# A change to a kernel

A Trainium2 kernel in Tile. Each change is traced through the code before it is run; then its result is given, and at the end why.

## The inputs

From the reference program:

~~~python
kernel_name = 'mk_cond_resid_d4_seqx_r4_c06ce8'
~~~

The reference program's inputs, by name, type and shape:

~~~text
x: float32 [32, 256, 256]
cond_1024: float32 [32, 256]
L0_cond_W_z: float32 [256, 256]
L0_cond_U_z: float32 [256, 256]
L0_cond_C_z: float32 [256, 256]
L0_cond_b_z: float32 [256]
L0_cond_W_r: float32 [256, 256]
L0_cond_U_r: float32 [256, 256]
L0_cond_C_r: float32 [256, 256]
L0_cond_b_r: float32 [256]
L0_cond_W: float32 [256, 256]
L0_cond_U: float32 [256, 256]
L0_cond_C: float32 [256, 256]
L0_cond_b: float32 [256]
L1_cond_W: float32 [256, 512]
L1_cond_b: float32 [256]
L1_cond_alpha: float32 [256]
L2_cond_W_f: float32 [256, 256]
L2_cond_b_f: float32 [256]
L2_cond_W_i: float32 [256, 256]
L2_cond_b_i: float32 [256]
L2_cond_W_h: float32 [256, 256]
L2_cond_b_h: float32 [256]
L3_cond_base_up: float32 [256, 256]
L3_cond_base_down: float32 [256, 256]
L3_cond_ln_gamma: float32 [256]
L3_cond_ln_beta: float32 [256]
L3_cond_W1: float32 [256, 256]
L3_cond_bias1: float32 [256]
L3_cond_W2: float32 [256, 8192]
L3_cond_bias2: float32 [8192]
~~~

## The kernel

This version passes the check below.

~~~python
from contextlib import ExitStack
import concourse.bass as bass
import concourse.tile as tile
from concourse import mybir
from concourse.masks import make_identity
from concourse._compat import with_exitstack
FP = mybir.dt.float32
BF = mybir.dt.bfloat16
AF = mybir.ActivationFunctionType
ALU = mybir.AluOpType
AX = mybir.AxisListType
PSUM = bass.MemoryType.PSUM
P = 128
B = 32
T = 256
D = 256
NC = D // P
TB = 8
Q = 4
SQ = P // Q
S = D // Q
NB = T // TB
R = 8
GB = 4
NG = B // GB
CT = 32
CB = 8
NH = T // CT
NW_H = 6
EPS = 1e-8
VECS = ["l1_alpha", "b_f", "b_i", "b_c", "gamma", "beta", "bias1"]
@with_exitstack
def kernel_body(ctx: ExitStack, tc: tile.TileContext, a, out: bass.AP):
    nc = tc.nc
    const = ctx.enter_context(tc.tile_pool(name="const", bufs=1))
    big = ctx.enter_context(tc.tile_pool(name="big", bufs=1))
    def load_w(pool, name):
        w = pool.tile([P, NC, D], FP, name=f"w_{name}", tag=f"w_{name}")
        nc.sync.dma_start(out=w, in_=a[name].rearrange("(k p) e -> p k e", p=P))
        return w
    ident = const.tile([P, P], FP, name="ident")
    make_identity(nc, ident)
    anew = const.tile([P, NC, T], FP, name="anew")
    eps_ln = const.tile([P, 1], FP, name="eps_ln")
    eps_log = const.tile([P, 1], FP, name="eps_log")
    eps_sq = const.tile([P, 1], FP, name="eps_sq")
    condT = const.tile([P, NC, B], FP, name="condT")
    vecs = const.tile([P, len(VECS), NC], FP, name="vecs")
    def flat(x):
        return x.rearrange("p c b -> p (c b)")
    def vec(name, c):
        i = VECS.index(name)
        return vecs[:, i, c : c + 1]
    X2 = big.tile([P, NC, B, T], FP, name="X2")
    hyT = const.tile([P, NC, B], FP, name="hyT")
    dram = ctx.enter_context(tc.tile_pool(name="dram", bufs=1, space=bass.MemoryType.DRAM))
    w_ada = dram.tile([B, R * 4 * D], FP, name="w_ada")
    adapted = [dram.tile([GB, P, 2, NC * D], FP, name=f"adapted_{g}") for g in range(NG)]
    waiting = [dram.tile([P, 3, NC, NW_H, CB * CT], FP, name=f"gates_{q}") for q in range(B // CB)]
    w_f, w_i, w_n = (
        big.tile([P, NC, D], FP, name=f"w_{name}", tag=f"w_{name}")
        for name in ("W_f", "W_i", "W_c")
    )
    gu = ctx.enter_context(tc.tile_pool(name="gate_units", bufs=2))
    def load_gate_weights(w, name):
        nc.sync.dma_start(out=w, in_=a[name].rearrange("(k p) e -> p k e", p=P))
    def gate_product(ps, w, e, k, rows, h0, h1):
        nc.tensor.matmul(
            ps[:, 0 : (h1 - h0) * (rows.stop - rows.start) * CT].rearrange(
                "p (h b t) -> p h b t", h=h1 - h0, t=CT
            ),
            w[:, k, e * P : (e + 1) * P],
            X2[:, k, rows, h0 * CT : h1 * CT].rearrange("p b (h t) -> p h b t", t=CT),
            start=(k == 0),
            stop=(k == NC - 1),
        )
    def gate_unit(h, q, e, banks):
        t = {}
        def multiply(name, w, k):
            gate_product(banks[name], w, e, k, slice(q * CB, (q + 1) * CB), h, h + 1)
        def unit_tile(name):
            t[name] = gu.tile([P, CB * CT], FP, name=f"gate_{name}", tag=f"gate_{name}")
            return t[name]
        def sigmoid(name):
            nc.scalar.activation(
                unit_tile(name), banks[name], AF.Sigmoid, bias=vec("b_" + name, e)
            )
        def add_up():
            nc.vector.tensor_add(unit_tile("s"), t["f"], t["i"])
        def guard():
            nc.vector.scalar_tensor_tensor(
                unit_tile("g"), t["s"], EPS, t["f"], ALU.mult, ALU.add
            )
        def store(name):
            nc.sync.dma_start(out=waiting[q][:, "gsi".index(name), e, h], in_=t[name])
        return multiply, sigmoid, add_up, guard, store
    gi = ctx.enter_context(tc.tile_pool(name="gates_in", bufs=1))
    gated = {}
    def fetch(g, i):
        name = "gsi"[i]
        pool, bufs = (gp, 2) if i == 2 and g % 3 else (gi, 1)
        tile_ = gated[name, g] = pool.tile(
            [P, NC, NH, GB * CT], FP, name=f"in_{name}", tag=f"in_{name}", bufs=bufs
        )
        q, half = divmod(g, CB // GB)
        cols = slice(half * GB * CT, (half + 1) * GB * CT)
        for e in range(NC):
            nc.sync.dma_start(out=tile_[:, e, 0:NW_H], in_=waiting[q][:, i, e, :, cols])
    with ExitStack() as rec:
        rw = rec.enter_context(tc.tile_pool(name="rec_w", bufs=1))
        xp = rec.enter_context(tc.tile_pool(name="rec_x", bufs=3))
        sp = rec.enter_context(tc.tile_pool(name="rec_s", bufs=6))
        ax = rec.enter_context(tc.tile_pool(name="aux", bufs=2))
        pa = rec.enter_context(tc.tile_pool(name="rec_pa", bufs=2, space=PSUM))
        px = rec.enter_context(tc.tile_pool(name="aux_ps", bufs=1, space=PSUM))
        U0, U1 = 2, 8
        U1_0 = 2
        CH = 256
        NW = R * 4 * D // (Q * CH)
        def four_banks(name):
            return px.tile([P, Q, 512], FP, name=name, tag="px")
        pg = px.tile([P, 2, CB * CT], FP, name="pg", tag="pg")
        def chunk_tile(name):
            return ax.tile([P, NC, Q, CH], FP, name=name, tag="w2")
        def weights(name, g):
            w = rw.tile([P, NC, Q, g * S], FP, name=f"w_{name}", tag=f"w_{name}")
            return w, a[name].rearrange("(k p) j n -> p k j n", p=P)
        def load_wq(name, g):
            w, src = weights(name, g)
            nc.sync.dma_start(out=w, in_=src)
            return w
        xTs = {}
        def load_x(i):
            xTs[i] = xp.tile([P, NC, TB, B], FP, name=f"xT_{i}", tag="xT")
            nc.sync.dma_start(out=xTs[i], in_=a["xT"][:, i])
        transfers, products, moves, additions, sigmoids, sums = ({} for _ in range(6))
        def at(when, t, f, *args):
            when.setdefault(t, []).append((f, args))
        v, v2 = (rw.tile([P, Q, CH], FP, name=name) for name in ("v", "v2"))
        part, parts = (rw.tile([P, Q, CH], BF, name=name) for name in ("part", "parts"))
        def cast(dst, src, half):
            hs = slice(2 * half, 2 * half + 2)
            nc.vector.tensor_copy(dst[:, hs], src[:, hs])
        def rest(i, half):
            hs = slice(2 * half, 2 * half + 2)
            nc.vector.scalar_tensor_tensor(
                v2[:, hs], part[:, hs], masks[i], (v2 if i else v)[:, hs], ALU.mult, ALU.add
            )
        with tc.manual_schedule():
            nc.scalar.preload_act_table_set("sqrt_and_others")
            row = rw.tile([P, Q, CH], FP, name="row")
            nc.vector.memset(row, 0.0)
            first = rw.tile([P, B], FP, name="first")
            nc.gpsimd.memset(first, 0.0)
            nc.gpsimd.memset(first[0:1], 1.0)
            nc.gpsimd.memset(eps_ln, 1e-5)
            def load_row(src):
                nc.sync.dma_start(
                    out=row[0:1].rearrange("p j n -> p (j n)"), in_=src.partition_broadcast(1)
                )
            cond = rw.tile([B, D], FP, name="cond")
            nc.sync.dma_start(out=cond, in_=a["cond"])
            nc.sync.dma_start(out=condT, in_=a["condT"].rearrange("(k p) b -> p k b", p=P))
            nc.sync.dma_start(out=vecs, in_=a["vecs"])
            load_row(a["bias_rows"])
            w_c = chunk_tile("w_c")[:, :, :, 0 : 3 * S]
            for k in range(NC):
                nc.sync.dma_start(
                    out=w_c[:, k], in_=a["C_rzh"][k * P : (k + 1) * P]
                )
            w_1 = load_w(rw, "W1")
            load_x(0)
            w_x = load_wq("W_rzh", 3)
            w_urz = load_wq("U_rz", 2)
            w_uh = load_wq("U_h", 1)
            w_1z = load_wq("l1_Wz", 1)
            w_1h = load_wq("l1_Wh", 1)
            load_x(1)
            down = load_w(rw, "base_down")
            up = load_w(rw, "base_upT")
            masks = []
            for s in range(1, 3):
                mask = rw.tile([P, 1], FP, name=f"mask_{s}")
                nc.gpsimd.memset(mask, -1.0)
                nc.gpsimd.memset(mask[0 : s * B], 0.0)
                masks.append(mask)
            eye3f = rw.tile([P, B], FP, name="eye3f")
            for s in range(1, 3):
                nc.gpsimd.tensor_add(
                    eye3f,
                    ident[:, 0:B] if s == 1 else eye3f,
                    ident[:, s * B : (s + 1) * B],
                )
            eye3 = rw.tile([P, B], BF, name="eye3")
            nc.gpsimd.tensor_copy(eye3, eye3f)
            mu = rw.tile([B, 1], FP, name="mu")
            nc.vector.tensor_reduce(mu, cond, AX.X, ALU.add)
            nc.vector.tensor_scalar(mu, mu, 1.0 / D, None, ALU.mult)
            xc = rw.tile([B, D], FP, name="xc")
            nc.vector.tensor_scalar(xc, cond, mu, None, ALU.subtract)
            sq = rw.tile([B, D], FP, name="sq")
            nc.vector.tensor_mul(sq, xc, xc)
            var = rw.tile([B, 1], FP, name="var")
            nc.vector.tensor_reduce(var, sq, AX.X, ALU.add)
            sd = rw.tile([B, 1], FP, name="sd")
            nc.scalar.activation(sd, var, AF.Sqrt, bias=eps_ln[:B], scale=1.0 / D)
            nc.scalar.preload_act_table_set("gelu_and_others")
            rs = rw.tile([B, 1], FP, name="rs")
            nc.vector.reciprocal(rs, sd)
            nc.vector.tensor_scalar(xc, xc, rs, None, ALU.mult)
            leak = rw.tile([P, NC], FP, name="leak")
            i = VECS.index("l1_alpha")
            nc.gpsimd.tensor_scalar(leak, vecs[:, i], -1.0, 1.0, ALU.mult, ALU.add)
            def rows_into(ps, j0):
                for s in range(Q):
                    nc.tensor.matmul(
                        ps[s * B : (s + 1) * B],
                        first,
                        row[:, j0 : j0 + 2].rearrange("p j n -> p (j n)"),
                        start=True,
                        stop=False,
                        skip_group_check=True,
                        tile_position=(0, s * B),
                    )
            ahead = four_banks("ahead")
            halves = [ahead[:, half] for half in range(2)]
            for half in range(2):
                rows_into(halves[half], 2 * half)
            pt, ph = (
                ahead[:, bank, 0 : NC * B].rearrange("p (c b) -> p c b", b=B) for bank in (2, 3)
            )
            for k in range(NC):
                if k == 1:
                    for e in range(NC):
                        nc.tensor.transpose(pt[:, e], xc[:, e * P : (e + 1) * P], ident[:B, :B])
                for half, pv in enumerate(halves):
                    hs = slice(2 * half, 2 * half + 2)
                    for s in range(Q):
                        nc.tensor.matmul(
                            pv[s * B : (s + 1) * B].rearrange("p (j n) -> p j n", j=2)[
                                :, :, 0 : 3 * S
                            ],
                            condT[:, k, :],
                            w_c[:, k, hs, :],
                            start=False,
                            stop=False,
                            skip_group_check=True,
                            tile_position=(0, s * B),
                        )
            cT = rw.tile([P, NC, B], FP, name="cT")
            for k in range(NC):
                nc.vector.tensor_scalar(
                    cT[:, k], pt[:, k], vec("gamma", k), vec("beta", k), ALU.mult, ALU.add
                )
            for half, pv in enumerate(halves):
                hs = slice(2 * half, 2 * half + 2)
                nc.vector.tensor_copy(v[:, hs].rearrange("p j n -> p (j n)"), pv)
            cast(part, v, 0)
            cast(part, v, 1)
            rest(0, 0)
            for e in range(NC):
                for k in range(NC):
                    nc.tensor.matmul(
                        ph[:, e],
                        w_1[:, k, e * P : (e + 1) * P],
                        cT[:, k, :],
                        start=(k == 0),
                        stop=(k == NC - 1),
                    )
            for e in range(NC):
                nc.scalar.activation(hyT[:, e, :], ph[:, e], AF.Gelu, bias=vec("bias1", e))
            nc.scalar.preload_act_table_set("sigmoid_and_others")
        for t, (f, *args) in (
            (1, (rest, 0, 1)),
            (2, (cast, part, v2, 0)),
            (3, (cast, part, v2, 1)),
            (4, (rest, 1, 0)),
            (5, (rest, 1, 1)),
            (6, (cast, parts, v2, 0)),
            (6, (cast, parts, v2, 1)),
        ):
            at(additions, t, f, *args)
        def piece(first, add, *args):
            t = max(first, piece.next)
            at(additions, t, add, *args)
            piece.next = t + 1
            return t
        piece.next = 0
        def ada_weights(n, t):
            c0 = n * Q * CH
            tiles = {}
            def load(k, half):
                if k == half == 0:
                    tiles["w2"] = chunk_tile("w2")
                hs = slice(2 * half, 2 * half + 2)
                at_col = c0 + 2 * half * CH
                nc.sync.dma_start(
                    out=tiles["w2"][:, k, hs],
                    in_=a["W2"][:, k, at_col : at_col + 2 * CH].rearrange(
                        "p (j n) -> p j n", j=2
                    ),
                )
            def load_bias():
                b2 = tiles["b2"] = ax.tile([P, CH], FP, name="b2", tag="b2")
                for j in range(Q):
                    nc.sync.dma_start(
                        out=b2[j * B : (j + 1) * B],
                        in_=a["bias2"][c0 + j * CH : c0 + (j + 1) * CH].partition_broadcast(B),
                    )
            def multiply(k):
                if k == 0:
                    tiles["pw"] = four_banks("pw")[:, 0, 0:CH]
                for j in range(Q):
                    done = nc.tensor.matmul(
                        tiles["pw"][j * B : (j + 1) * B],
                        hyT[:, k, :],
                        tiles["w2"][:, k, j, :],
                        start=(k == 0),
                        stop=(k == NC - 1),
                        skip_group_check=True,
                        tile_position=(0, j * B),
                    )
                return done
            def move():
                wn = tiles["wn"] = ax.tile([P, CH], FP, name="wn", tag="wn")
                nc.scalar.copy(wn, tiles["pw"])
            def add(half):
                wn, hs = tiles["wn"], bass.ts(half, CH // 2)
                return nc.gpsimd.tensor_add(wn[:, hs], wn[:, hs], tiles["b2"][:, hs])
            def store():
                for j in range(Q):
                    nc.sync.dma_start(
                        out=w_ada[:, c0 + j * CH : c0 + (j + 1) * CH],
                        in_=tiles["wn"][j * B : (j + 1) * B],
                    )
            for k in range(NC):
                for half in range(2):
                    at(transfers, t - 5 + 2 * k + half, load, k, half)
            at(transfers, t - 2, load_bias)
            for k in range(NC):
                at(products, t + k, multiply, k)
            at(moves, t + 2, move)
            for half in range(2):
                at(additions, t + 2 + half, add, half)
            at(transfers, t + 4, store)
        A1, B1, A2, B2 = range(4)
        CUTS = [slice(c * D // 5, (c + 1) * D // 5) for c in range(5)]
        wbs = {}
        def ada_rows(g):
            wb = wbs[g] = ax.tile([P, 4, D], FP, name="wb", tag="wb")
            for j in range(GB):
                nc.sync.dma_start(
                    out=wb[j * SQ : j * SQ + R],
                    in_=w_ada[g * GB + j].rearrange("(r s d) -> r s d", s=4, d=D),
                )
        def ada_matrix(g, m, c, t):
            left, right, base = ((A2, B2, down), (B1, A1, up))[m]
            pw = four_banks("pw")[:, :, 0:D]
            ws = {}
            def multiply():
                for j in range(GB):
                    rows = slice(j * SQ, j * SQ + R)
                    nc.tensor.matmul(
                        pw[:, j],
                        wbs[g][rows, left, c * P : (c + 1) * P],
                        wbs[g][rows, right, :],
                        start=True,
                        stop=True,
                        tile_position=(j * SQ, 0),
                    )
            def add(cut):
                if cut.start == 0:
                    ws[g] = ax.tile([P, GB, D], FP, name="wm", tag="wm")
                nc.vector.tensor_add(
                    ws[g][:, :, cut],
                    pw[:, :, cut],
                    base[:, c, cut].unsqueeze(1).to_broadcast([P, GB, cut.stop - cut.start]),
                )
            def store(j):
                nc.sync.dma_start(
                    out=adapted[g][j, :, m, c * D : (c + 1) * D], in_=ws[g][:, j]
                )
            at(products, t, multiply)
            for cut in CUTS:
                done = piece(t + 1, add, cut)
            for j in range(GB):
                at(transfers, done + 1 + j // 2, store, j)
            return done
        t = 5
        for n in range(NW):
            ada_weights(n, t)
            t += 4
        t += 4
        for g in range(NG):
            at(transfers, t - 3 if g == 0 else t - 8, ada_rows, g)
            for m in range(2):
                for c in range(NC):
                    t = 1 + ada_matrix(g, m, c, t)
        for i, (w, name) in enumerate(((w_f, "W_f"), (w_i, "W_i"), (w_n, "W_c"))):
            at(transfers, 26 + 2 * i, load_gate_weights, w, name)
        free = [t for t in range(CT + 3, T) if t not in products]
        free = sorted(free + list(range(T - 24, T - 4, 2)))
        for h in range(NW_H):
            for q in range(B // CB):
                for e in range(NC):
                    while free[0] < (h + 1) * CT + 3:
                        free.pop(0)
                    multiply, sigmoid, add_up, guard, store = gate_unit(
                        h, q, e, {"f": pg[:, 0], "i": pg[:, 1]}
                    )
                    for name, w in (("f", w_f), ("i", w_i)):
                        for k in range(NC):
                            t = free.pop(0)
                            at(products, t, multiply, name, w, k)
                        at(sigmoids, t, sigmoid, name)
                    at(sums, t + 1, add_up)
                    at(sums, t + 2, guard)
                    for n, name in enumerate("isg"):
                        at(transfers, t + 2 + n // 2 + (n == 2), store, name)
        assert max(*transfers, *products, *moves, *additions, *sums) <= T
        def due(when, t):
            return [f(*args) for f, args in when.get(t, ())]
        def product(ps, cols, hT, w):
            for k in range(NC):
                for j in range(Q):
                    last = nc.tensor.matmul(
                        ps[j * B : (j + 1) * B, cols],
                        hT[:, k, :],
                        w[:, k, j, :],
                        start=False,
                        stop=False,
                        skip_group_check=True,
                        tile_position=(0, j * B),
                    )
            return last
        def after(later, earlier):
            tc.add_manual_dep(
                later.ins,
                earlier.ins.name,
                mybir.DependencyInfo(mybir.DependencyClass.Sync, mybir.DependencyReason.DATA),
                reason="a wait taken early",
            )
        def begin(tag, cols, steps, t):
            n = cols.stop - cols.start
            left, right = (ident[:, 0:B], v) if t < 8 else (eye3, parts)
            ps = pa.tile([P, 512], FP, name=f"p_{tag}", tag=f"p_{tag}", bufs=2 if tag == "0" else 1)
            for j in range(Q):
                nc.tensor.matmul(
                    ps[j * B : (j + 1) * B, 0 : steps * n].rearrange("p (u n) -> p u n", n=n),
                    left,
                    right[:, j, cols].unsqueeze(1).to_broadcast([P, steps, n]),
                    start=True,
                    stop=False,
                    skip_group_check=True,
                    tile_position=(0, j * B),
                )
            return ps
        def cols_0(t, first, last):
            at = t // 2 % U0 * 3 * S
            return slice(at + first * S, at + (last + 1) * S)
        def cols_1(s):
            u = s if s < U1_0 else (s - U1_0) % U1
            return slice(u * S, (u + 1) * S)
        def step_tile(name):
            return sp.tile([P, NC, B], FP, name=name, tag=name)
        others = [rw.tile([P, S, 2], FP, name=f"other_{i}") for i in range(4)]
        for other in others:
            nc.gpsimd.memset(other, 0.0)
        def pair_tile(name, bufs=3):
            return sp.tile([P, S, 2], FP, name=name, tag=name, bufs=bufs)
        def multiply_add(name, other, pairs, parts=1):
            done = pair_tile(name)
            for part in range(parts):
                ns = bass.ts(part, S // parts)
                nc.vector.tensor_tensor_scan(
                    *(x[:, ns].rearrange("p n u -> p (n u)") for x in (done, other, pairs)), 0.0,
                    ALU.mult, ALU.add,
                )
            return done[:, :, 1]
        def turned(name, src):
            dst = step_tile(name)
            for c in range(NC):
                nc.vector.transpose(dst[:, c], src[:, bass.ts(c, B)])
            return dst
        def by_chunk(x):
            return x.rearrange("p (c b) -> p c b", b=B)
        def x_of(t):
            return xTs[t // TB][:, :, t % TB, :]
        p_0, p_1, pairs1, h1s = {}, {}, {}, {}
        def project(t):
            if t // 2 % U0 == 0:
                ps = begin("0", slice(0, 3 * S), U0, t)
                for u in range(U0):
                    p_0[t + 2 * u] = ps
            return product(p_0[t], cols_0(t, 0, 2), x_of(t), w_x)
        def begin_1(s, steps):
            ps = begin("1", slice(3 * S, 4 * S), steps, s)
            for u in range(steps):
                p_1[s + u] = ps
        with tc.manual_schedule():
            h1T = condT
            project(0)
            late = None
            def finish_1():
                nonlocal h1T
                s, pre = late
                h1T = h1s[s] = step_tile("h1T")
                nc.scalar.activation(flat(h1T), pre, AF.Tanh)
            def residual(s):
                return nc.gpsimd.tensor_add(
                    X2[:, :, :, s], by_chunk(pairs1.pop(s)[:, :, 0]), h1s.pop(s)
                )
            for t in range(T + 1):
                s, run0, run1 = t - 1, t < T, t >= 1
                due(transfers, t)
                if run0 and t % TB == 0 and t // TB + 2 < NB:
                    load_x(t // TB + 2)
                if run0:
                    keep = pair_tile("keep")
                    z, kept = keep[:, :, 0], keep[:, :, 1]
                    if t > 0:
                        rz_done = product(p_0[t], cols_0(t, 0, 1), hT, w_urz)
                        r = sp.tile([P, S], FP, name="r", tag="r")
                        nc.scalar.activation(r, p_0[t][:, cols_0(t, 0, 0)], AF.Sigmoid)
                    else:
                        nc.gpsimd.memset(kept, 0.0)
                    z_done = nc.scalar.activation(z, p_0[t][:, cols_0(t, 1, 1)], AF.Sigmoid)
                if late is not None:
                    finish_1()
                    late = None
                due(moves, t)
                due(products, t)
                if run1:
                    if s == 0:
                        begin_1(0, U1_0)
                    done = product(p_1[s], cols_1(s), by_chunk(pairs1[s][:, :, 0]), w_1z)
                    if run0:
                        after(done, z_done)
                rh_done = kept_done = None
                if run0 and t > 0:
                    rh = sp.tile([P, S], FP, name="rh", tag="rh")
                    for c in range(NC):
                        cs = bass.ts(c, B)
                        rh_done = nc.vector.tensor_mul(rh[:, cs], r[:, cs], h[:, cs])
                    rhT = turned("rhT", rh)
                    product(p_0[t], cols_0(t, 2, 2), rhT, w_uh)
                    kept_done = nc.vector.scalar_tensor_tensor(
                        kept, z, 1.0, h, ALU.subtract, ALU.mult, reverse0=True
                    )
                    after(kept_done, rz_done)
                if t >= 3:
                    done = residual(t - 3)
                    if rh_done is not None:
                        after(done, rh_done)
                for done in due(additions, t):
                    if done is not None:
                        after(done, kept_done)
                due(sums, t)
                if run1:
                    product(p_1[s], cols_1(s), h1T, w_1h)
                if run0:
                    other = others[t % 2]
                    nc.scalar.activation(other[:, :, 1], p_0[t][:, cols_0(t, 2, 2)], AF.Tanh)
                    h = multiply_add("h", other, keep, NC)
                    hT = turned("hT", h)
                    pairs1[t] = pair_tile("pairs1", 6)
                    nc.gpsimd.tensor_add(by_chunk(pairs1[t][:, :, 0]), x_of(t), hT)
                    if t + 1 < T:
                        project(t + 1)
                if run1:
                    gt = sp.tile([P, S], FP, name="gt", tag="gt")
                    nc.scalar.activation(gt, p_1[s][:, cols_1(s)], AF.Sigmoid)
                    for c in range(NC):
                        nc.scalar.activation(
                            by_chunk(pairs1[s][:, :, 1])[:, c], h1T[:, c], AF.Copy,
                            scale=leak[:, c : c + 1],
                        )
                    if t % U1 == U1_0 and run0:
                        begin_1(t, min(U1, T - t))
                    due(sigmoids, t)
                    other = others[2 + t % 2]
                    nc.vector.transpose(other[:, :, 1], gt)
                    late = s, multiply_add("pre", other, pairs1[s])
            for g, i in ((0, 2), (0, 0), (0, 1)):
                fetch(g, i)
            finish_1()
            for s in (T - 2, T - 1):
                residual(s)
    nc.gpsimd.memset(anew, 1.0)
    nc.gpsimd.memset(anew[:, :, 0:1], 0.0)
    nc.gpsimd.memset(eps_log, EPS)
    nc.gpsimd.memset(eps_sq, EPS * EPS)
    gp = ctx.enter_context(tc.tile_pool(name="cum_g", bufs=2))
    ap = ctx.enter_context(tc.tile_pool(name="ad", bufs=4))
    pp = ctx.enter_context(tc.tile_pool(name="cum_ps", bufs=2, space=PSUM))
    def group_tile(name, bufs=None, cols=T):
        return gp.tile([P, GB, NC, cols], FP, name=name, tag=name, bufs=bufs)
    fs, ss, ccs, ws, pcs, parts_f = {}, {}, {}, {}, {}, {}
    matrices, mids, ys = {}, {}, {}
    LATE = slice(NW_H, NH)
    def late_gates(g, e):
        ps = pp.tile([P, 2, 256], FP, name="ps_g", tag="ps_g")
        for gate, w in enumerate((w_f, w_i)):
            for k in range(NC):
                gate_product(ps[:, gate], w, e, k, slice(g * GB, (g + 1) * GB), NW_H, NH)
        dst = parts_f[g, e] = gu.tile([P, 256], FP, name="gate_f", tag="gate_f")
        nc.scalar.activation(dst, ps[:, 0], AF.Sigmoid, bias=vec("b_f", e))
        nc.scalar.activation(late(g, "i", e), ps[:, 1], AF.Sigmoid, bias=vec("b_i", e))
    def late(g, name, e):
        return gated[name, g][:, e, LATE].rearrange("p h n -> p (h n)")
    def late_sum(g, e):
        return nc.vector.tensor_add(late(g, "s", e), parts_f[g, e], late(g, "i", e))
    def late_guard(g, e):
        return nc.vector.scalar_tensor_tensor(
            late(g, "g", e), late(g, "s", e), EPS, parts_f.pop((g, e)), ALU.mult, ALU.add
        )
    def candidate(g, u):
        r, e = divmod(u, NC)
        b0 = g * GB + r * 2
        ps = pp.tile([P, 512], FP, name="ps_c", tag="ps_c")
        pcs[g, u] = ps.rearrange("p (h n) -> p h n", h=NH)
        for k in range(NC):
            gate_product(ps, w_n, e, k, slice(b0, b0 + 2), 0, NH)
    def weigh(g, u):
        r, e = divmod(u, NC)
        m = gated["i", g][:, e, :, r * 2 * CT : (r + 1) * 2 * CT]
        return nc.vector.scalar_tensor_tensor(
            m, pcs.pop((g, u)), vec("b_c", e), m, ALU.add, ALU.mult
        )
    def logs(g, q):
        if g not in fs:
            fs[g], ss[g] = group_tile("f", 1), group_tile("s", 1)
        for name, dst, eps in (("g", fs[g], eps_sq), ("s", ss[g], eps_log)):
            nc.scalar.activation(
                dst[:, 2 * q : 2 * q + 2].rearrange("p b e (h t) -> p (e h) b t", t=CT),
                gated[name, g].rearrange("p e h (b t) -> p (e h) b t", t=CT)[
                    :, :, 2 * q : 2 * q + 2
                ],
                AF.Ln,
                bias=eps,
            )
    def sum_logs(g, b, e):
        if g not in ccs:
            ccs[g], ws[g] = group_tile("cc", cols=T + 1), group_tile("w")
            nc.gpsimd.memset(ccs[g][:, :, :, 0:1], 0.0)
        return nc.vector.tensor_tensor_scan(
            ccs[g][:, b, e, 1 : T + 1], fs[g][:, b, e], ss[g][:, b, e], 0.0,
            ALU.add, ALU.subtract,
        )
    def exponents(g, b):
        return nc.vector.tensor_add(ws[g][:, b], ccs[g][:, b, :, 0:T], ss[g][:, b])
    def exps(g, b):
        for e in range(NC):
            w, cc = ws[g][:, b, e], ccs[g][:, b, e]
            nc.scalar.activation(w, w, AF.Exp, bias=cc[:, T : T + 1], scale=-1.0)
        cc = ccs[g][:, b, :, 1 : T + 1]
        nc.scalar.activation(cc, cc, AF.Exp)
    def scale_new(g, b):
        w = ws[g][:, b].rearrange("p e (h t) -> p (e h) t", t=CT)
        m = gated["i", g].rearrange("p e h n -> p (e h) n")[:, :, b * CT : (b + 1) * CT]
        return nc.vector.tensor_mul(w, m, w)
    def sum_new(g, b):
        w = flat(ws[g][:, b])
        return nc.vector.tensor_tensor_scan(w, flat(anew), w, 0.0, ALU.mult, ALU.add)
    def add_first(g, b, e):
        row, w = g * GB + b, ws[g][:, b, e]
        return nc.vector.scalar_tensor_tensor(
            w, ccs[g][:, b, e, 1 : T + 1], condT[:, e, row : row + 1], w, ALU.mult, ALU.add
        )
    def add_hidden(g, b):
        x = X2[:, :, g * GB + b, :]
        after(nc.gpsimd.tensor_add(x, x, ws[g][:, b]), on_vector)
    def load_matrices(row):
        wt = matrices[row] = ap.tile([P, 2, NC, D], FP, name="wt", tag="wt")
        nc.sync.dma_start(
            out=wt.rearrange("p m c d -> p m (c d)"), in_=adapted[row // GB][row % GB]
        )
    def times(row, m, src):
        ps = pp.tile([P, NC, T], FP, name="ps_l3", tag="ps_l3", bufs=4)
        for e in range(NC):
            for k in range(NC):
                nc.tensor.matmul(
                    ps[:, e, :],
                    matrices[row][:, m, k, e * P : (e + 1) * P],
                    src[:, k, :],
                    start=(k == 0),
                    stop=(k == NC - 1),
                )
        return ps
    def middle(g, b):
        row = g * GB + b
        ps = times(row, 0, X2[:, :, row, :])
        mids[row] = ap.tile([P, NC, T], FP, name="mid", tag="mid", bufs=5)
        nc.scalar.activation(mids[row], ps, AF.Gelu)
    def last(g, b):
        row = g * GB + b
        ys[row] = times(row, 1, mids.pop(row))
    def finish(g, b):
        row = g * GB + b
        y = ap.tile([P, NC, T], FP, name="y", tag="y")
        done = nc.vector.tensor_add(y, ys.pop(row), X2[:, :, row, :])
        nc.sync.dma_start(out=out[:, row], in_=y)
        if row + GB < B:
            load_matrices(row + GB)
        return done
    STAGES = {
        "lf": (late_gates, 0), "ls": (late_sum, 0), "lg": (late_guard, 0),
        "c": (candidate, 0), "m": (weigh, 0), "ln": (logs, 0), "in": (fetch, -1),
        "sum": (sum_logs, 1), "w": (exponents, 1), "exp": (exps, 1),
        "new": (scale_new, 2), "cum": (sum_new, 2), "h0": (add_first, 2), "x": (add_hidden, 2),
        "mid": (middle, 2), "last": (last, 2), "y": (finish, 2),
    }
    TURN = """
        lf:0 new:2 new:3 cum:2 sum:0.0 mid:1 in:2 mid:0 sum:1.0 cum:3 h0:2.0 lf:1 sum:0.1
        sum:3.1 last:1 sum:1.1 sum:3.0 w:1 exp:1 h0:3.1 h0:2.1 w:0 ls:0 h0:3.0 ls:1 c:0
        sum:2.0 w:3 lg:0 lg:1 x:2 m:0 y:1 x:3 exp:0 last:0 c:1 m:1 exp:3 c:3 y:0 mid:2 mid:3
        new:1 sum:2.1 new:0 w:2 cum:0 cum:1 c:2 h0:0.1 h0:0.0 exp:2 ln:1 h0:1.1 h0:1.0 ln:0
        last:2 x:1 m:3 last:3 y:2 in:1 x:0 m:2 in:0 y:3
    """
    with tc.manual_schedule():
        for row in range(GB):
            load_matrices(row)
        tables, on_vector = False, None
        for turn in range(NG + 2):
            for word in TURN.split():
                name, place = word.split(":")
                f, ago = STAGES[name]
                args = [int(n) for n in place.split(".")]
                if name in ("new", "cum", "h0", "x") and args[0] < 2:
                    ago -= 1
                g = turn - ago
                if not 0 <= g < NG:
                    continue
                if name in ("exp", "ln"):
                    if not tables:
                        nc.scalar.preload_act_table_set("natural_log_exp_and_others")
                    tables = True
                elif name in ("lf", "mid"):
                    tables = False
                on_vector = f(g, *args) or on_vector
def _laid_out(v):
    import numpy as np
    v = {k: np.asarray(x) for k, x in v.items()}
    packed = [
        v["L1_cond_alpha"], v["L2_cond_b_f"], v["L2_cond_b_i"], v["L2_cond_b_h"],
        v["L3_cond_ln_gamma"], v["L3_cond_ln_beta"], v["L3_cond_bias1"],
    ]
    w1 = v["L1_cond_W"].T
    w2 = v["L3_cond_W2"].reshape(NC, P, 4, D, R).transpose(1, 0, 4, 2, 3)
    def quarters(*ws):
        cut = [w.reshape(*w.shape[:-1], NC, Q, SQ) for w in ws]
        x = np.stack(cut, axis=-4)
        x = np.moveaxis(x, -2, -4)
        return x.reshape(*x.shape[:-4], Q, len(ws) * S)
    named = {
        "xT": v["x"].reshape(B, NB, TB, NC, P).transpose(4, 1, 3, 2, 0),
        "cond": v["cond_1024"],
        "condT": v["cond_1024"].T,
        "vecs": np.stack(packed).reshape(len(VECS), NC, P).transpose(2, 0, 1),
        "C_rzh": quarters(v["L0_cond_C_r"], v["L0_cond_C_z"], v["L0_cond_C"]),
        "W_rzh": quarters(v["L0_cond_W_r"], v["L0_cond_W_z"], v["L0_cond_W"]),
        "U_rz": quarters(v["L0_cond_U_r"], v["L0_cond_U_z"]),
        "U_h": quarters(v["L0_cond_U"]),
        "l1_Wz": quarters(w1[D:]), "l1_Wh": quarters(w1[:D]),
        "bias_rows": quarters(
            v["L0_cond_b_r"], v["L0_cond_b_z"], v["L0_cond_b"], v["L1_cond_b"]
        ).reshape(-1),
        "W_f": v["L2_cond_W_f"].T, "W_i": v["L2_cond_W_i"].T, "W_c": v["L2_cond_W_h"].T,
        "base_down": v["L3_cond_base_down"], "base_upT": v["L3_cond_base_up"].T,
        "W1": v["L3_cond_W1"],
        "W2": w2.reshape(P, NC, R * 4 * D),
        "bias2": v["L3_cond_bias2"].reshape(4, D, R).transpose(2, 0, 1).reshape(-1),
    }
    return {k: np.ascontiguousarray(x) for k, x in named.items()}
def kernel(**inputs):
    import numpy as np
    import concourse.bacc as bacc
    from concourse.bass_utils import run_bass_kernel_spmd
    nc = bacc.Bacc("TRN2", target_bir_lowering=False, num_devices=1)
    arrays, args = {}, {}
    for name, x in _laid_out(inputs).items():
        arrays[f"in_{name}_dram"] = x
        args[name] = nc.dram_tensor(
            f"in_{name}_dram", x.shape, mybir.dt.from_np(x.dtype), kind="ExternalInput"
        ).ap()
    out = nc.dram_tensor("out_0_dram", (P, B, NC, T), FP, kind="ExternalOutput").ap()
    with tile.TileContext(nc) as tc:
        kernel_body(tc, args, out)
    r = run_bass_kernel_spmd(nc, [arrays], core_ids=[0])
    y = np.asarray(r.results[0]["out_0_dram"]).reshape(P, B, NC, T)
    return np.ascontiguousarray(y.transpose(1, 3, 2, 0)).reshape(B, T, D)
~~~

## The check

Each version is built for the chip and then run in the instruction-level simulator with its race detector on. The run must end, and the outputs must be finite and agree with the reference within bounds. A version can fail by a data race, a semaphore race, a deadlock, NaN or inf, wrong values, a read of memory that it has not written, or a refusal by the build. The simulator fills memory that was never written with NaN and refuses most reads of bytes that still belong to an earlier tile. Tile gives a tile its slot at its first write; tiles of one tag take their slots in the order in which the code first writes them, while other ready work may be reordered; a deadlock over slots is found when the kernel is built.

## Change 1, to the kernel above

~~~diff
--- before.py
+++ after.py
@@ -96,32 +96,48 @@
         return multiply, sigmoid, add_up, guard, store
     gi = ctx.enter_context(tc.tile_pool(name="gates_in", bufs=1))
     gated = {}
-    def fetch(g, i):
+    def fetch_chunk(g, i, e):
         name = "gsi"[i]
-        pool, bufs = (gp, 2) if i == 2 and g % 3 else (gi, 1)
-        tile_ = gated[name, g] = pool.tile(
-            [P, NC, NH, GB * CT], FP, name=f"in_{name}", tag=f"in_{name}", bufs=bufs
-        )
+        if e == 0:
+            pool, bufs = (gp, 2) if i == 2 and g % 3 else (gi, 1)
+            gated[name, g] = pool.tile(
+                [P, NC, NH, GB * CT], FP, name=f"in_{name}", tag=f"in_{name}", bufs=bufs
+            )
         q, half = divmod(g, CB // GB)
         cols = slice(half * GB * CT, (half + 1) * GB * CT)
+        nc.sync.dma_start(out=gated[name, g][:, e, 0:NW_H], in_=waiting[q][:, i, e, :, cols])
+    def fetch(g, i):
         for e in range(NC):
-            nc.sync.dma_start(out=tile_[:, e, 0:NW_H], in_=waiting[q][:, i, e, :, cols])
+            fetch_chunk(g, i, e)
+    am = ctx.enter_context(tc.tile_pool(name="matrices", bufs=4))
+    matrices = {}
+    def load_matrix(row, m):
+        if m == 0:
+            matrices[row] = am.tile([P, 2 * NC * D], FP, name="wt", tag="wt").rearrange(
+                "p (m c d) -> p m c d", m=2, d=D
+            )
+        nc.sync.dma_start(
+            out=flat(matrices[row][:, m]), in_=adapted[row // GB][row % GB, :, m]
+        )
     with ExitStack() as rec:
         rw = rec.enter_context(tc.tile_pool(name="rec_w", bufs=1))
         xp = rec.enter_context(tc.tile_pool(name="rec_x", bufs=3))
         sp = rec.enter_context(tc.tile_pool(name="rec_s", bufs=6))
         ax = rec.enter_context(tc.tile_pool(name="aux", bufs=2))
         pa = rec.enter_context(tc.tile_pool(name="rec_pa", bufs=2, space=PSUM))
-        px = rec.enter_context(tc.tile_pool(name="aux_ps", bufs=1, space=PSUM))
+        ahead = ExitStack()
+        ph_pool = ahead.enter_context(tc.tile_pool(name="ahead_ps", bufs=1, space=PSUM))
         U0, U1 = 2, 8
         U1_0 = 2
         CH = 256
         NW = R * 4 * D // (Q * CH)
         def four_banks(name):
             return px.tile([P, Q, 512], FP, name=name, tag="px")
-        pg = px.tile([P, 2, CB * CT], FP, name="pg", tag="pg")
         def chunk_tile(name):
-            return ax.tile([P, NC, Q, CH], FP, name=name, tag="w2")
+            return [
+                am.tile([P, Q * CH], FP, name=name, tag="wt").rearrange("p (j n) -> p j n", j=Q)
+                for k in range(NC)
+            ]
         def weights(name, g):
             w = rw.tile([P, NC, Q, g * S], FP, name=f"w_{name}", tag=f"w_{name}")
             return w, a[name].rearrange("(k p) j n -> p k j n", p=P)
@@ -163,10 +179,10 @@
             nc.sync.dma_start(out=condT, in_=a["condT"].rearrange("(k p) b -> p k b", p=P))
             nc.sync.dma_start(out=vecs, in_=a["vecs"])
             load_row(a["bias_rows"])
-            w_c = chunk_tile("w_c")[:, :, :, 0 : 3 * S]
+            w_c = [w[:, :, 0 : 3 * S] for w in chunk_tile("w_c")]
             for k in range(NC):
                 nc.sync.dma_start(
-                    out=w_c[:, k], in_=a["C_rzh"][k * P : (k + 1) * P]
+                    out=w_c[k], in_=a["C_rzh"][k * P : (k + 1) * P]
                 )
             w_1 = load_w(rw, "W1")
             load_x(0)
@@ -222,13 +238,10 @@
                         skip_group_check=True,
                         tile_position=(0, s * B),
                     )
-            ahead = four_banks("ahead")
-            halves = [ahead[:, half] for half in range(2)]
+            halves = [ph_pool.tile([P, 512], FP, name=f"pv_{half}") for half in range(2)]
             for half in range(2):
                 rows_into(halves[half], 2 * half)
-            pt, ph = (
-                ahead[:, bank, 0 : NC * B].rearrange("p (c b) -> p c b", b=B) for bank in (2, 3)
-            )
+            pt, ph = (ph_pool.tile([P, NC, B], FP, name=name) for name in ("pt", "ph"))
             for k in range(NC):
                 if k == 1:
                     for e in range(NC):
@@ -241,7 +254,7 @@
                                 :, :, 0 : 3 * S
                             ],
                             condT[:, k, :],
-                            w_c[:, k, hs, :],
+                            w_c[k][:, hs, :],
                             start=False,
                             stop=False,
                             skip_group_check=True,
@@ -270,6 +283,9 @@
             for e in range(NC):
                 nc.scalar.activation(hyT[:, e, :], ph[:, e], AF.Gelu, bias=vec("bias1", e))
             nc.scalar.preload_act_table_set("sigmoid_and_others")
+            ahead.close()
+        px = rec.enter_context(tc.tile_pool(name="aux_ps", bufs=1, space=PSUM))
+        pg = px.tile([P, 2, CB * CT], FP, name="pg", tag="pg")
         for t, (f, *args) in (
             (1, (rest, 0, 1)),
             (2, (cast, part, v2, 0)),
@@ -295,7 +311,7 @@
                 hs = slice(2 * half, 2 * half + 2)
                 at_col = c0 + 2 * half * CH
                 nc.sync.dma_start(
-                    out=tiles["w2"][:, k, hs],
+                    out=tiles["w2"][k][:, hs],
                     in_=a["W2"][:, k, at_col : at_col + 2 * CH].rearrange(
                         "p (j n) -> p j n", j=2
                     ),
@@ -314,7 +330,7 @@
                     done = nc.tensor.matmul(
                         tiles["pw"][j * B : (j + 1) * B],
                         hyT[:, k, :],
-                        tiles["w2"][:, k, j, :],
+                        tiles["w2"][k][:, j, :],
                         start=(k == 0),
                         stop=(k == NC - 1),
                         skip_group_check=True,
@@ -417,6 +433,10 @@
                     at(sums, t + 2, guard)
                     for n, name in enumerate("isg"):
                         at(transfers, t + 2 + n // 2 + (n == 2), store, name)
+        for n, (i, e) in enumerate((i, e) for i in (2, 0, 1) for e in range(NC)):
+            at(transfers, T - 40 + 2 * n, fetch_chunk, 0, i, e)
+        for n, (row, m) in enumerate((row, m) for row in range(GB) for m in range(2)):
+            at(transfers, T - 28 + 2 * n, load_matrix, row, m)
         assert max(*transfers, *products, *moves, *additions, *sums) <= T
         def due(when, t):
             return [f(*args) for f, args in when.get(t, ())]
@@ -484,6 +504,9 @@
             return dst
         def by_chunk(x):
             return x.rearrange("p (c b) -> p c b", b=B)
+        def by_halves(dst, src, function):
+            for c in range(NC):
+                nc.scalar.activation(dst[:, bass.ts(c, B)], src[:, bass.ts(c, B)], function)
         def x_of(t):
             return xTs[t // TB][:, :, t % TB, :]
         p_0, p_1, pairs1, h1s = {}, {}, {}, {}
@@ -521,7 +544,7 @@
                     if t > 0:
                         rz_done = product(p_0[t], cols_0(t, 0, 1), hT, w_urz)
                         r = sp.tile([P, S], FP, name="r", tag="r")
-                        nc.scalar.activation(r, p_0[t][:, cols_0(t, 0, 0)], AF.Sigmoid)
+                        by_halves(r, p_0[t][:, cols_0(t, 0, 0)], AF.Sigmoid)
                     else:
                         nc.gpsimd.memset(kept, 0.0)
                     z_done = nc.scalar.activation(z, p_0[t][:, cols_0(t, 1, 1)], AF.Sigmoid)
@@ -560,7 +583,7 @@
                     product(p_1[s], cols_1(s), h1T, w_1h)
                 if run0:
                     other = others[t % 2]
-                    nc.scalar.activation(other[:, :, 1], p_0[t][:, cols_0(t, 2, 2)], AF.Tanh)
+                    by_halves(other[:, :, 1], p_0[t][:, cols_0(t, 2, 2)], AF.Tanh)
                     h = multiply_add("h", other, keep, NC)
                     hT = turned("hT", h)
                     pairs1[t] = pair_tile("pairs1", 6)
@@ -581,8 +604,6 @@
                     other = others[2 + t % 2]
                     nc.vector.transpose(other[:, :, 1], gt)
                     late = s, multiply_add("pre", other, pairs1[s])
-            for g, i in ((0, 2), (0, 0), (0, 1)):
-                fetch(g, i)
             finish_1()
             for s in (T - 2, T - 1):
                 residual(s)
@@ -596,7 +617,7 @@
     def group_tile(name, bufs=None, cols=T):
         return gp.tile([P, GB, NC, cols], FP, name=name, tag=name, bufs=bufs)
     fs, ss, ccs, ws, pcs, parts_f = {}, {}, {}, {}, {}, {}
-    matrices, mids, ys = {}, {}, {}
+    mids, ys = {}, {}
     LATE = slice(NW_H, NH)
     def late_gates(g, e):
         ps = pp.tile([P, 2, 256], FP, name="ps_g", tag="ps_g")
@@ -671,10 +692,8 @@
         x = X2[:, :, g * GB + b, :]
         after(nc.gpsimd.tensor_add(x, x, ws[g][:, b]), on_vector)
     def load_matrices(row):
-        wt = matrices[row] = ap.tile([P, 2, NC, D], FP, name="wt", tag="wt")
-        nc.sync.dma_start(
-            out=wt.rearrange("p m c d -> p m (c d)"), in_=adapted[row // GB][row % GB]
-        )
+        for m in range(2):
+            load_matrix(row, m)
     def times(row, m, src):
         ps = pp.tile([P, NC, T], FP, name="ps_l3", tag="ps_l3", bufs=4)
         for e in range(NC):
@@ -718,8 +737,6 @@
         last:2 x:1 m:3 last:3 y:2 in:1 x:0 m:2 in:0 y:3
     """
     with tc.manual_schedule():
-        for row in range(GB):
-            load_matrices(row)
         tables, on_vector = False, None
         for turn in range(NG + 2):
             for word in TURN.split():
~~~

### Trace

1. Hunks in order.
- `fetch` is split into `fetch_chunk(g, i, e)`. The tile is made at `e == 0`; tags `in_g`, `in_s`, `in_i` are kept.
- New pool `am` (4 slots, tag `wt`) and `load_matrix(row, m)`.
- PSUM: `px` leaves the top of `rec`; a temporary `ahead_ps` pool takes its place.
- `chunk_tile` returns two 4 KiB tiles of tag `wt` in place of one 8 KiB `w2` tile.
- `w_c[k]` and `tiles["w2"][k]` index a list.
- `halves`, `pt`, `ph` become four tiles of `ahead_ps`; `ahead.close()` follows, then `px` and `pg`.
- New transfers: `fetch_chunk(0, i, e)` at `T - 40 + 2 * n`, `load_matrix(row, m)` at `T - 28 + 2 * n`.
- `by_halves` splits the sigmoid of `r` and one tanh in two.
- Removed: the three fetches after the loop, the `matrices` dict and `wt` tiles of `ap`, and the first `load_matrices` loop.

2. SBUF space. `w2` held 2 × 2·4·256·4 B = 16384 B in `aux`; `wt` held 4 × 4096 B = 16384 B in `ad`. Now `am` holds 4 × 4·256·4 B = 16384 B across both phases. Each phase loses 16384 B and gains 16384 B, so neither total changes.

3. PSUM banks. `pa` needs two banks for `p_0` and one for `p_1`. `ahead_ps` has `pv_0`, `pv_1`, `pt`, `ph`, one bank each: 7 in all. After the close, `px` needs 4 for tag `px` and 1 for `pg` (2·256·4 = 2048 B): 8 of 8. The pool opened last is closed first, so the nesting holds. `four_banks` reads `px` only when called, and its first call is in the `multiply` of chunk 0 at t = 5 or in `ada_matrix`, after the assignment. Bits: `rows_into` starts each 32-partition quadrant with `start=True` over 512 columns before the `start=False` products. Whether closing a pool inside `manual_schedule` is special, the Trainium skill does not say.

4. Slots of `wt`. The order of first writes is `w_c` 0, 1, then chunk 0 (slots 2, 3; loads at t = 0 to 3), chunk 1 (slots 0, 1; loads at 4 to 7), chunk 2 (slots 2, 3; first load at 8). Chunk 2 needs the products of chunk 0, at t = 5 and 6, which are issued earlier. `NW` = 8·4·256/1024 = 8, so chunk 7 multiplies at 33 and 34. Matrices of rows 0 to 3 are first written at 228, 232, 236, 240, long after. No cycle appears.

5. Does `load_matrix` for rows 0 to 3 read written bytes? It reads `adapted[0]`. The first `ada_matrix` has t = 5 + 32 + 4 = 41; adds run 42 to 46, so the next t is 47, a period of 6. Group 0 is t = 41, 47, 53, 59, with its last stores at 65 and 66. Reads begin at 228. `store(j)` with both `m` and both `c` covers the whole row, so the read is covered.

6. Does `fetch_chunk(0, i, e)` read written bytes? The reader is `in_=waiting[q][:, i, e, :, cols]`, with q = 0: every h from 0 to 5. The reads fall at t = 216 (i, e=0), 218 (i, e=1), 220 and 222 (g), 224 and 226 (s). The writer is `out=waiting[q][:, "gsi".index(name), e, h]`, in `gate_unit`, scheduled through `free`. The time of the unit h = 5, q = 0 has to be worked out.

7. `products` holds 41 + 6m for m = 0 to 31, the last at 227. `free` starts at 35 and lacks those; 232, 234, ..., 250 occur twice. Each unit pops 4 entries, and each h has 8 units, hence 32 entries.
- h = 0: 35–40 (6), five runs of five from 42–46 to 66–70 (25), then 72. Ends at 72.
- h = 1 (floor 67): 73–76, five runs 78–106 (29 so far), 108–110. Ends at 110.
- h = 2 (floor 99): 111, 112, six runs 114–148. Ends at 148.
- h = 3 (floor 131): six runs 150–184, then 186, 187. Ends at 187.
- h = 4 (floor 163): 188–190, five runs 192–220 (28 so far), 222–225. Ends at 225.
- h = 5 (floor 195): begins at 226.

8. The unit h = 5, q = 0, e = 0 takes 226, 228, 229, 230. The sigmoid of `i` is at 230, `add_up` at 231, `guard` at 232; stores of `i` and `s` at 232, of `g` at 234. The unit e = 1 takes 231, 232, 232, 233, with stores at 235, 235, 237. All six fetches, at 216 to 226, are issued before all six of these stores. Even ignoring the sort, the floor of h = 5 is 195, so only the crowding of `free` decides, and it puts the writes later.

9. Can anything restore the order? Dependencies are traced in code order. `due(transfers, t)` traces the fetch at 216 before the store at 232, so the fetch takes no wait on that store; the store waits on the fetch as a write after a read. Within `manual_schedule` the two are on the sync queue in that order. The h = 5 slice of `waiting[0]` therefore has no writer before it is read. No other line writes `waiting`. `waiting[0]` is a tile already written at h = 0 to 4, and the build need not object.

10. What is read? The DRAM tile `gates_0` at h = 5 is memory never written, which the simulator fills with NaN. The copy would put it into `in_i[:, e, 5]`, then into `weigh` and `logs`, and so into the output of rows 0 to 3. Other groups are fetched by `TURN` after the loop, when all stores have been issued.

11. Remaining places. In `fetch_chunk` the expression `(gp, 2) if i == 2 and g % 3 else (gi, 1)` does not evaluate `gp` at g = 0, so no undefined name. Latest new transfer 242 ≤ T. `by_halves` writes two 32-column halves covering all 64; `other[:, :, 1]` keeps its stride of two fp32 in SBUF, legal for ScalarE. `load_matrices` at `row + GB` is still called from `finish`, and `matrices` is now the outer dict under the same name.

12. Weighing. Space, banks, slots and names hold. The fault is certain on every schedule: group 0's gates for h = 5 are fetched at 216 to 226 and stored at 232 to 237. The forecast is a read of DRAM bytes never written. If only the values were tested, the same fault would show as NaN; the cause, met first, is the unwritten read.

Verdict before the run: it reads memory that it has not written, or goes out of bounds (chance of passing: 3 in 100).

### Result

The version produced NaN or inf.

~~~text
NonfiniteError: gates_0_85 has 16384 nan elements, 16.666666666666664%
~~~

## Trying a fix

Steps 6 to 8 found it. In `gates_0`, the 16384 NaN elements are one of six h slices of a fetch of 128·6·128 = 98304: h = 5. Group 0's fetches must follow its last store, at 237; shifting their base keeps them inside the loop.

~~~diff
--- before.py
+++ after.py
@@ -435,5 +435,5 @@
                         at(transfers, t + 2 + n // 2 + (n == 2), store, name)
         for n, (i, e) in enumerate((i, e) for i in (2, 0, 1) for e in range(NC)):
-            at(transfers, T - 40 + 2 * n, fetch_chunk, 0, i, e)
+            at(transfers, T - 18 + 2 * n, fetch_chunk, 0, i, e)
         for n, (row, m) in enumerate((row, m) for row in range(GB) for m in range(2)):
             at(transfers, T - 28 + 2 * n, load_matrix, row, m)
~~~

The six fetches now fall at 238, 240, ..., 248, all after the last store of `waiting[0]` at 237, so each takes its dependency on every h slice. They stay within T, and the sync queue meets the stores first, so no cycle arises. Tiles, space and slots do not change. The matrix loads read `adapted[0]`, complete at 66. The remaining risk is a later fault in the moved pools that the NaN hid. Chance of passing: 93 in 100.

The patched version passed the check.

The pass confirms that with the six fetches at 238 to 248, behind the last store into `waiting[0]` at 237, the gates arrive written; the patched version was not run on a chip. This cures the fault. It gives up 22 steps of the lead that the change wanted, but the fetches stay inside the loop. A base taken from the store times handed out through `free` would serve too, and would follow a changed schedule.

## Why change 1 failed

The rule comes from the code and the check: a read takes what earlier-traced writes left, and memory never written holds NaN in the simulator. In the passing kernel the same read was protected by `fetch(g, i)` standing after the step loop, when every store of the gates had been traced.

The fault would hold on a chip too, though none was run: the fetch would copy leftover DRAM bytes into the gates of batch rows 0 to 3.

The trace in hindsight. The cause was right, though step 12 and the verdict expected a report of an unwritten read, and the check reported the same bytes as NaN. Steps 7 and 8 decided it, by running `free` down to the first units of h = 5. Step 10 names only `in_i` as the copy's target, but `logs` reads `in_g` and `in_s`, whose fetches miss the same h slice. The way of the NaN from these tiles to the output was not run. Step 3's doubt about closing a pool inside `manual_schedule` is settled as far as the build and the simulator go, since the patched version passes with `ahead.close()` unchanged.

To carry over. When a fetch is moved from after a loop to fixed times inside it, work out the time of the last store it reads, by running the list that hands out the stores' times, and compare the two.
